# One-hot table staging: one three-slot ring for high and low parts, with low parts kept in DRAM from block 1 for blocks 2 and 3

A Trainium2 kernel in raw Bass, reviewed for correctness before it was run.

## The reference

~~~python
import numpy as np
import jax
import jax.numpy as jnp
def _softmax(x, axis=-1):
    return jax.nn.softmax(x, axis=axis)
def _gelu(x):
    return jax.nn.gelu(x, approximate=True)
def _silu(x):
    return jax.nn.silu(x)
def _sigmoid(x):
    return jax.nn.sigmoid(x)
def _layernorm(x, axis=-1, eps=1e-05):
    m = jnp.mean(x, axis=axis, keepdims=True)
    v = jnp.var(x, axis=axis, keepdims=True)
    return (x - m) / jnp.sqrt(v + eps)
def _scatter_add(tgt, idx, src, axis=0):
    return tgt.at[idx].add(src)
def _segment_sum(src, seg, n):
    return jax.ops.segment_sum(src, seg, n)
kernel_name = 'mk_dlrm_tower_d1_rec_r8_e3bb91'
def setup_inputs(seed: int=0):
    np.random.seed(seed)
    _w = jnp.asarray
    def _rec_inputs():
        import jax
        import jax.numpy as jnp
        _tk = jax.random.key(seed)
        ids = jnp.stack([jax.random.randint(jax.random.fold_in(_tk, 200 + f), (2048,), 0, v, jnp.int32) for f, v in enumerate([125000, 12500, 12500, 1000, 1000, 12500, 1250, 12500, 12500, 1000, 1250, 12500, 12500, 1000, 1000, 12500, 1250, 1000, 1250, 12500, 1000, 1000, 1000, 1000, 1000, 1000])], axis=1)
        tbl_0 = 0.05 * jax.random.normal(jax.random.fold_in(_tk, 500 + 0), (125000, 128), jnp.float32)
        tbl_1 = 0.05 * jax.random.normal(jax.random.fold_in(_tk, 500 + 1), (12500, 128), jnp.float32)
        tbl_2 = 0.05 * jax.random.normal(jax.random.fold_in(_tk, 500 + 2), (12500, 128), jnp.float32)
        tbl_3 = 0.05 * jax.random.normal(jax.random.fold_in(_tk, 500 + 3), (1000, 128), jnp.float32)
        tbl_4 = 0.05 * jax.random.normal(jax.random.fold_in(_tk, 500 + 4), (1000, 128), jnp.float32)
        tbl_5 = 0.05 * jax.random.normal(jax.random.fold_in(_tk, 500 + 5), (12500, 128), jnp.float32)
        tbl_6 = 0.05 * jax.random.normal(jax.random.fold_in(_tk, 500 + 6), (1250, 128), jnp.float32)
        tbl_7 = 0.05 * jax.random.normal(jax.random.fold_in(_tk, 500 + 7), (12500, 128), jnp.float32)
        tbl_8 = 0.05 * jax.random.normal(jax.random.fold_in(_tk, 500 + 8), (12500, 128), jnp.float32)
        tbl_9 = 0.05 * jax.random.normal(jax.random.fold_in(_tk, 500 + 9), (1000, 128), jnp.float32)
        tbl_10 = 0.05 * jax.random.normal(jax.random.fold_in(_tk, 500 + 10), (1250, 128), jnp.float32)
        tbl_11 = 0.05 * jax.random.normal(jax.random.fold_in(_tk, 500 + 11), (12500, 128), jnp.float32)
        tbl_12 = 0.05 * jax.random.normal(jax.random.fold_in(_tk, 500 + 12), (12500, 128), jnp.float32)
        tbl_13 = 0.05 * jax.random.normal(jax.random.fold_in(_tk, 500 + 13), (1000, 128), jnp.float32)
        tbl_14 = 0.05 * jax.random.normal(jax.random.fold_in(_tk, 500 + 14), (1000, 128), jnp.float32)
        tbl_15 = 0.05 * jax.random.normal(jax.random.fold_in(_tk, 500 + 15), (12500, 128), jnp.float32)
        tbl_16 = 0.05 * jax.random.normal(jax.random.fold_in(_tk, 500 + 16), (1250, 128), jnp.float32)
        tbl_17 = 0.05 * jax.random.normal(jax.random.fold_in(_tk, 500 + 17), (1000, 128), jnp.float32)
        tbl_18 = 0.05 * jax.random.normal(jax.random.fold_in(_tk, 500 + 18), (1250, 128), jnp.float32)
        tbl_19 = 0.05 * jax.random.normal(jax.random.fold_in(_tk, 500 + 19), (12500, 128), jnp.float32)
        tbl_20 = 0.05 * jax.random.normal(jax.random.fold_in(_tk, 500 + 20), (1000, 128), jnp.float32)
        tbl_21 = 0.05 * jax.random.normal(jax.random.fold_in(_tk, 500 + 21), (1000, 128), jnp.float32)
        tbl_22 = 0.05 * jax.random.normal(jax.random.fold_in(_tk, 500 + 22), (1000, 128), jnp.float32)
        tbl_23 = 0.05 * jax.random.normal(jax.random.fold_in(_tk, 500 + 23), (1000, 128), jnp.float32)
        tbl_24 = 0.05 * jax.random.normal(jax.random.fold_in(_tk, 500 + 24), (1000, 128), jnp.float32)
        tbl_25 = 0.05 * jax.random.normal(jax.random.fold_in(_tk, 500 + 25), (1000, 128), jnp.float32)
        _rk = jax.random.fold_in(_tk, 7)
        r_bottom_output = -0.000520686 + 1.00062 * jax.random.normal(jax.random.fold_in(_rk, 101), (2048, 128), jnp.float32)
        W_top1 = 0.0456912 * jax.random.normal(jax.random.fold_in(_tk, 801), (479, 512), jnp.float32)
        W_top2 = 0.0441942 * jax.random.normal(jax.random.fold_in(_tk, 802), (512, 256), jnp.float32)
        W_top3 = 0.0625 * jax.random.normal(jax.random.fold_in(_tk, 803), (256, 1), jnp.float32)
        b_top1 = jnp.zeros((512,), jnp.float32)
        b_top2 = jnp.zeros((256,), jnp.float32)
        return (r_bottom_output, ids, tbl_0, tbl_1, tbl_2, tbl_3, tbl_4, tbl_5, tbl_6, tbl_7, tbl_8, tbl_9, tbl_10, tbl_11, tbl_12, tbl_13, tbl_14, tbl_15, tbl_16, tbl_17, tbl_18, tbl_19, tbl_20, tbl_21, tbl_22, tbl_23, tbl_24, tbl_25, W_top1, b_top1, W_top2, b_top2, W_top3)
    r_bottom_output, ids, tbl_0, tbl_1, tbl_2, tbl_3, tbl_4, tbl_5, tbl_6, tbl_7, tbl_8, tbl_9, tbl_10, tbl_11, tbl_12, tbl_13, tbl_14, tbl_15, tbl_16, tbl_17, tbl_18, tbl_19, tbl_20, tbl_21, tbl_22, tbl_23, tbl_24, tbl_25, W_top1, b_top1, W_top2, b_top2, W_top3 = _rec_inputs()
    def _L0_rec_setup():
        import jax, jax.numpy as jnp
        import numpy as np
        NUM_FEATURES = 27
        _TRIU_I, _TRIU_J = np.triu_indices(NUM_FEATURES, k=1)
        key = jax.random.key(seed)
        k1, k2 = jax.random.split(key)
        bottom_output = jax.random.normal(k1, (2048, 128), dtype=jnp.float32)
        embeddings = jax.random.normal(k2, (2048, 26, 128), dtype=jnp.float32)
        return {'bottom_output': bottom_output, 'embeddings': embeddings}
    _L0_rec_all = _L0_rec_setup()
    _L0_rec_in = {k: v for k, v in _L0_rec_all.items() if k in ()}
    del _L0_rec_all
    return {'r_bottom_output': r_bottom_output, 'ids': ids, 'tbl_0': tbl_0, 'tbl_1': tbl_1, 'tbl_2': tbl_2, 'tbl_3': tbl_3, 'tbl_4': tbl_4, 'tbl_5': tbl_5, 'tbl_6': tbl_6, 'tbl_7': tbl_7, 'tbl_8': tbl_8, 'tbl_9': tbl_9, 'tbl_10': tbl_10, 'tbl_11': tbl_11, 'tbl_12': tbl_12, 'tbl_13': tbl_13, 'tbl_14': tbl_14, 'tbl_15': tbl_15, 'tbl_16': tbl_16, 'tbl_17': tbl_17, 'tbl_18': tbl_18, 'tbl_19': tbl_19, 'tbl_20': tbl_20, 'tbl_21': tbl_21, 'tbl_22': tbl_22, 'tbl_23': tbl_23, 'tbl_24': tbl_24, 'tbl_25': tbl_25, 'W_top1': W_top1, 'b_top1': b_top1, 'W_top2': W_top2, 'b_top2': b_top2, 'W_top3': W_top3}
def reference(r_bottom_output, ids, tbl_0, tbl_1, tbl_2, tbl_3, tbl_4, tbl_5, tbl_6, tbl_7, tbl_8, tbl_9, tbl_10, tbl_11, tbl_12, tbl_13, tbl_14, tbl_15, tbl_16, tbl_17, tbl_18, tbl_19, tbl_20, tbl_21, tbl_22, tbl_23, tbl_24, tbl_25, W_top1, b_top1, W_top2, b_top2, W_top3):
    import jax
    import jax.numpy as jnp
    def _L0_rec_ref(bottom_output, embeddings):
        import jax, jax.numpy as jnp
        import numpy as np
        NUM_FEATURES = 27
        _TRIU_I, _TRIU_J = np.triu_indices(NUM_FEATURES, k=1)
        all_emb = jnp.concatenate([bottom_output[:, None, :], embeddings], axis=1)
        gram = jnp.einsum('bfd,bgd->bfg', all_emb, all_emb)
        return gram[:, _TRIU_I, _TRIU_J]
    e = jnp.stack([tbl_0[ids[:, 0]], tbl_1[ids[:, 1]], tbl_2[ids[:, 2]], tbl_3[ids[:, 3]], tbl_4[ids[:, 4]], tbl_5[ids[:, 5]], tbl_6[ids[:, 6]], tbl_7[ids[:, 7]], tbl_8[ids[:, 8]], tbl_9[ids[:, 9]], tbl_10[ids[:, 10]], tbl_11[ids[:, 11]], tbl_12[ids[:, 12]], tbl_13[ids[:, 13]], tbl_14[ids[:, 14]], tbl_15[ids[:, 15]], tbl_16[ids[:, 16]], tbl_17[ids[:, 17]], tbl_18[ids[:, 18]], tbl_19[ids[:, 19]], tbl_20[ids[:, 20]], tbl_21[ids[:, 21]], tbl_22[ids[:, 22]], tbl_23[ids[:, 23]], tbl_24[ids[:, 24]], tbl_25[ids[:, 25]]], axis=1)
    z = _L0_rec_ref(r_bottom_output, e)
    z = z.reshape(z.shape[0], -1)
    h = jnp.concatenate([z, r_bottom_output], axis=1)
    h = jnp.maximum(h @ W_top1 + b_top1, 0.0)
    h = jnp.maximum(h @ W_top2 + b_top2, 0.0)
    y = h @ W_top3
    return y
_drawn_inputs = setup_inputs
def setup_inputs(seed=0):
    import zlib
    import numpy as np
    out = dict(_drawn_inputs(seed))
    spreads = {'b_top1': (0.0, 0.1), 'b_top2': (0.0, 0.1)}
    factors = {}
    for name, (base, spread) in spreads.items():
        noise = np.random.default_rng([zlib.crc32(name.encode()), seed]).standard_normal(out[name].shape)
        drawn = base * np.exp(spread * noise) if base else spread * noise
        out[name] = jnp.asarray(drawn.astype(out[name].dtype))
    for name, factor in factors.items():
        out[name] = (out[name] * factor).astype(out[name].dtype)
    return out
~~~

## The kernel before

This version passed the check below.

~~~python
from contextlib import ExitStack
import concourse.bass as bass
from concourse import mybir
P = 128
D = 128
BATCH = 2048
TABLES = 26
SLOTS = TABLES + 1
BLOCK_TILES = 4
TILES = BATCH // P
BLOCKS = TILES // BLOCK_TILES
BLOCK = P * BLOCK_TILES
HIDDEN1, HIDDEN2 = 512, 256
M1, M2 = HIDDEN1 // P, HIDDEN2 // P
ONEHOT = [3, 4, 9, 13, 14, 17, 20, 21, 22, 23, 24]
LOOKUPS = (9, 10, 10, 9)
ALWAYS = min(LOOKUPS)
ONEHOT_ROWS = 1000
CHUNKS = 8
ACT_CHUNK = 5
DVE_PARTS = CHUNKS - 1
ROW_PARTS = ONEHOT_ROWS // CHUNKS
EVEN_PARTS = ROW_PARTS // 16 * 16
GATHERED = [f for f in range(TABLES) if f not in ONEHOT] + ONEHOT[:ALWAYS - 1:-1]
NG = TABLES - ALWAYS
SLOT_TABLES = GATHERED + ONEHOT[:ALWAYS]
SLOT_OF = [1 + SLOT_TABLES.index(f) for f in ONEHOT]
GROUP = 4
ROWS_RING = 2
FIRST_TILES = 2
HIGH_RING = 2
LOW_RING = 4
WANTED_RING = 3
PACK = 4
GRAM = SLOTS - 1
RUN = P // PACK
WIDE = PACK * GRAM
BANK = 512
BANK_GROUPS = 4
CHUNK_GROUPS = 2 * BANK_GROUPS
TILE_CHUNKS = RUN // CHUNK_GROUPS
FEATURE_RING = 5
PRODUCTS_RING = 2
LAST_ROW = (PACK - 1) * SLOTS + GRAM
PARTS = [(b, 0, BLOCK_TILES) for b in range(BLOCKS - 1)] + [(BLOCKS - 1, 0, 2), (BLOCKS - 1, 2, BLOCK_TILES)]
PAIR_TILES = 3
TRIPLES = [(24, 26), (21, 24), (18, 20), (15, 18), (12, 14), (9, 11), (6, 8), (3, 5), (1, 2)]
assert sum(n for _, n in TRIPLES) == P and all(n >= g + 2 for g, n in TRIPLES[:-1])
FIRST_ROW = [sum(n for _, n in TRIPLES[:i]) for i in range(len(TRIPLES))]
K1 = PAIR_TILES + 1
F32 = mybir.dt.float32
F32R = mybir.dt.float32r
I32 = mybir.dt.int32
ALU = mybir.AluOpType
ACT = mybir.ActivationFunctionType
def groups_of(t):
    n = TABLES - LOOKUPS[t // BLOCK_TILES]
    return [min(GROUP, n - g) for g in range(0, n, GROUP)]
LENGTH = {"lookup": 41, "gram": 16, "layer1": 27, "layer2": 52, "output": 10, "turn": 5}
GATHER_LENGTH = 13
GATHER_START = 60
def products_and_lookups():
    def gram(t):
        return [("gram", t, j) for j in range(TILE_CHUNKS)]
    def with_layers(t, part):
        g = gram(t)
        l = [("layer1", part, m) for m in range(M1)]
        return [g[0], l[0], g[1], *l[1:], g[2], ("layer2", part, 0), g[3], ("output", part, 0)]
    def spread(some, others):
        steps, taken = [], 0
        for i, step in enumerate(some):
            steps.append(step)
            upto = (i + 1) * len(others) // len(some)
            steps += others[taken:upto]
            taken = upto
        return steps
    def lookups(b):
        return [("lookup", b, i) for i in range(LOOKUPS[b])]
    steps = lookups(0)
    for b in range(BLOCKS - 1):
        t = b * BLOCK_TILES
        steps += gram(t)
        steps += with_layers(t + 1, b - 1) if b else gram(t + 1)
        some = lookups(b + 1)
        steps += gram(t + 2) + some[:2] + spread(some[2:-3], gram(t + 3)) + some[-3:]
    t, last = TILES - BLOCK_TILES, len(PARTS) - 1
    steps += gram(t) + with_layers(t + 1, last - 2) + gram(t + 2)
    for part in (last - 1, last):
        steps += [("layer1", part, m) for m in range(M1)] + [("layer2", part, 0), ("output", part, 0)]
        steps += gram(t + 3) if part < last else []
    return steps
def order():
    turns = [("turn", t, g) for t in range(TILES) for g in range(len(groups_of(t)))]
    steps, now, gathered = [], 0, GATHER_START
    grams = 0
    def turn():
        nonlocal now, gathered
        step = turns.pop(0)
        gathered += groups_of(step[1])[step[2]] * GATHER_LENGTH
        now = max(now, gathered) + LENGTH["turn"]
        steps.append(step)
    def rows_are_there():
        t, g = turns[0][1:]
        return t < grams // TILE_CHUNKS + FEATURE_RING and gathered + groups_of(t)[g] * GATHER_LENGTH <= now
    for step in products_and_lookups():
        if turns and rows_are_there():
            turn()
        while step[0] == "gram" and turns and turns[0][1] <= step[1]:
            turn()
        steps.append(step)
        now += LENGTH[step[0]]
        grams += step[0] == "gram"
    return steps
ORDER = order()
LOOKUP_STEPS = [step for step in ORDER if step[0] == "lookup"]
def accumulations():
    number = {}
    for kind, b, i in ORDER:
        if kind in ("lookup", "layer1", "output"):
            number[kind, b, i] = len(number)
        if kind == "layer2":
            for m in range(M2):
                number[kind, b, m] = len(number)
    return number
FILL = accumulations()
PAIRS_AFTER = {("lookup", b + 1, LOOKUPS[b + 1] - 2): b for b in range(BLOCKS - 1)}
PAIRS_AFTER["gram", TILES - 2, 1] = len(PARTS) - 2
def lookup_number(b, i):
    return sum(LOOKUPS[:b]) + i
def follows_layers(n):
    at = ORDER.index(LOOKUP_STEPS[n])
    before = ORDER.index(LOOKUP_STEPS[n - 1])
    return any(kind == "layer2" for kind, _, _ in ORDER[before:at])
def lookup_after_layers(b):
    at = ORDER.index(("layer2", b, 0))
    later = [n for n, step in enumerate(LOOKUP_STEPS) if ORDER.index(step) > at]
    return later[0] if later else None
def dlrm_tower(nc, xT, ids, onehot_ids, row_numbers, gathered, onehot_tables, w1, b1, w2, b2, w3, square, out):
    with ExitStack() as ctx:
        def sb(name, shape, dt=F32):
            return ctx.enter_context(nc.sbuf_tensor(name, shape, dt))
        def sb_as(raw_name, name, shape):
            with nc.sbuf_tensor(raw_name, shape, F32) as raw:
                pass
            return raw, sb(name, shape, F32R)
        def psum(name, shape):
            return ctx.enter_context(nc.psum_tensor(name, shape, F32))
        def sem(name):
            return ctx.enter_context(nc.semaphore(name))
        identity = sb("identity", [P, P])
        index = sb("index", [P, TILES, NG], I32)
        rows = sb("rows", [P, ROWS_RING, NG, D])
        features = sb("features", [P, FEATURE_RING, P // 2, SLOTS, 2])
        bottom = sb("bottom", [P, BLOCK])
        bottom_hi = sb("bottom_hi", [P, BLOCK], F32R)
        bottom_lo = sb("bottom_lo", [P, BLOCK], F32R)
        row_number = sb("row_number", [P, CHUNKS + 2])
        distance = sb("distance", [P, BLOCK])
        table_hi = sb("table_hi", [P, HIGH_RING, CHUNKS, D], F32R)
        table_raw, table_lo = sb_as("table_raw", "table_lo", [P, LOW_RING, CHUNKS, D])
        wanted = sb("wanted", [P, WANTED_RING, BLOCK], I32)
        products = sb("products", [P, PRODUCTS_RING, PACK, GRAM, RUN])
        pairs_hi = sb("pairs_hi", [P, BLOCK_TILES, PACK, PAIR_TILES, RUN], F32R)
        pairs, pairs_lo = sb_as("pairs", "pairs_lo", [P, BLOCK_TILES, PACK, PAIR_TILES, RUN])
        w1_hi = sb("w1_hi", [P, K1, HIDDEN1], F32R)
        w1_raw, w1_lo = sb_as("w1_raw", "w1_lo", [P, K1, HIDDEN1])
        w2_hi = sb("w2_hi", [P, M1, HIDDEN2], F32R)
        w2_raw, w2_lo = sb_as("w2_raw", "w2_lo", [P, M1, HIDDEN2])
        b1_sb = sb("b1_sb", [P, M1])
        b2_sb = sb("b2_sb", [P, M2])
        w3_sb = sb("w3_sb", [P, M2])
        h1_and, onehot = sb_as("h1", "onehot", [P, CHUNKS, BLOCK])
        h1 = h1_and[:, M1:2 * M1]
        h1_hi = onehot[:, 0:M1]
        h1_lo = onehot[:, M1:2 * M1]
        h2 = [pairs[:, :, :, 1 + m, :] for m in range(M2)]
        y_sb = sb("y_sb", [1, BLOCK])
        turned = psum("turned", [P, 2, GROUP, P])
        gram = psum("gram", [P, 2, 2, BANK])
        acc = psum("acc", [P, 2, BLOCK])
        index_landed = [sem(f"index_landed{h}") for h in range(2)]
        rows_landed = [[sem(f"rows_landed{r}_{g}") for g in range(-(-NG // GROUP))] for r in range(ROWS_RING)]
        bottom_landed = sem("bottom_landed")
        raw_landed = [sem(f"raw_landed{r}") for r in range(LOW_RING)]
        wanted_landed = [sem(f"wanted_landed{r}") for r in range(WANTED_RING)]
        w1_landed = sem("w1_landed")
        w2_landed = sem("w2_landed")
        small_landed = sem("small_landed")
        row_number_landed = sem("row_number_landed")
        square_landed = [sem(f"square_landed{r}") for r in range(PRODUCTS_RING)]
        pairs_landed = sem("pairs_landed")
        out_landed = sem("out_landed")
        identity_zero = sem("identity_zero")
        identity_ready = sem("identity_ready")
        transposed = sem("transposed")
        grammed = sem("grammed")
        onehot_used = sem("onehot_used")
        accumulated = sem("accumulated")
        turned_out = sem("turned_out")
        act_products = sem("act_products")
        acc_out = sem("acc_out")
        table_high = sem("table_high")
        distance_ready = sem("distance_ready")
        act_chunk_ready = sem("act_chunk_ready")
        weights_high = sem("weights_high")
        dve_products = sem("dve_products")
        table_split = sem("table_split")
        onehot_ready = sem("onehot_ready")
        weights_split = sem("weights_split")
        slot0_ready = sem("slot0_ready")
        bottom_high = sem("bottom_high")
        bottom_split = sem("bottom_split")
        pairs_high = sem("pairs_high")
        pairs_split = sem("pairs_split")
        h1_high = sem("h1_high")
        h1_split = sem("h1_split")
        ACT_CHUNKS = (1, 3)
        DVE_CHUNKS = tuple(j for j in range(TILE_CHUNKS) if j not in ACT_CHUNKS)
        def landings(ring, n):
            return 16 * (n // ring + 1)
        def groups_before(t):
            return sum(len(groups_of(s)) for s in range(t))
        def rows_count(t, g):
            return 16 * sum(groups_of(s)[g] for s in range(t % ROWS_RING, t + 1, ROWS_RING) if g < len(groups_of(s)))
        def chunks_taken(chunks, n):
            return sum(j % TILE_CHUNKS in chunks for j in range(n))
        def pieces(b):
            at = b * BLOCK_TILES % FEATURE_RING
            n = min(BLOCK_TILES, FEATURE_RING - at)
            return [(at, 0, n)] + ([(0, n, BLOCK_TILES - n)] if n < BLOCK_TILES else [])
        def slot_of(at, tiles, slot):
            return features[:, at:at + tiles, :, slot, :]
        def tiles(part, of):
            return of[:, PARTS[part][1]:PARTS[part][2]]
        def samples(part, of):
            return of[:, PARTS[part][1] * P:PARTS[part][2] * P]
        def width(part):
            return P * (PARTS[part][2] - PARTS[part][1])
        def at_least(eng, semaphore, count):
            if count > 0:
                eng.wait_ge(semaphore, count)
        def load_table(eng, n, i):
            of = onehot_tables[i].rearrange("(p c) d -> p c d", c=CHUNKS)
            for at in (slice(0, EVEN_PARTS), slice(EVEN_PARTS, ROW_PARTS)):
                eng.dma_start(table_raw[at, n % LOW_RING], of[at]).then_inc(raw_landed[n % LOW_RING], 16)
        def store_place(eng, t, s):
            b, q = divmod(t, BLOCK_TILES)
            eng.dma_start(square[b % 2, q, s],
                          products[SLOTS * s:SLOTS * s + GRAM, t % PRODUCTS_RING, s].rearrange("f g t -> f (g t)")
                          ).then_inc(square_landed[t % PRODUCTS_RING], 16)
        def load_triple(eng, part, i):
            (g, n), row, (b, first, end) = TRIPLES[i], FIRST_ROW[i], PARTS[part]
            eng.dma_start(pairs[row:row + n, first:end].rearrange("f q s k t -> f (q s) (k t)"),
                          square[b % 2, first:end, :, 0:n, (g - 1) * RUN:(g - 1 + PAIR_TILES) * RUN].rearrange(
                              "q s f n -> f (q s) n")).then_inc(pairs_landed, 16)
        block = ctx.enter_context(nc.Block())
        @block.sync
        def _(sp):
            def load_raw(n):
                b, i = LOOKUP_STEPS[n][1:]
                if n >= LOW_RING:
                    sp.wait_ge(accumulated, FILL[LOOKUP_STEPS[n - LOW_RING]] + 1)
                load_table(sp, n, i)
            def load_wanted(n):
                b, i = LOOKUP_STEPS[n][1:]
                if n >= WANTED_RING:
                    sp.wait_ge(onehot_ready, (n - WANTED_RING + 1) * DVE_PARTS)
                    sp.wait_ge(act_chunk_ready, n - WANTED_RING + 1)
                sp.dma_start(wanted[:, n % WANTED_RING, :],
                             onehot_ids[i:i + 1, b * BLOCK:(b + 1) * BLOCK].to_broadcast([P, BLOCK])
                             ).then_inc(wanted_landed[n % WANTED_RING], 16)
            def load_bottom(b):
                at_least(sp, bottom_split, b)
                sp.dma_start(bottom[:], xT[:, b * BLOCK:(b + 1) * BLOCK]).then_inc(bottom_landed, 16)
            def load_index(part):
                tiles = slice(0, FIRST_TILES) if part == 0 else slice(FIRST_TILES, TILES)
                sp.dma_start(index[:, tiles], ids[:, tiles]).then_inc(index_landed[part], 16)
            def store_products(t):
                sp.wait_ge(act_products, chunks_taken(ACT_CHUNKS, (t + 1) * TILE_CHUNKS))
                sp.wait_ge(dve_products, chunks_taken(DVE_CHUNKS, (t + 1) * TILE_CHUNKS))
                for s in range(PACK):
                    store_place(sp, t, s)
            def load_pairs(part):
                b, first, end = PARTS[part]
                for t in range(b * BLOCK_TILES + end - PRODUCTS_RING, b * BLOCK_TILES + end):
                    sp.wait_ge(square_landed[t % PRODUCTS_RING], (t // PRODUCTS_RING + 1) * PACK * 16)
                if part:
                    sp.wait_ge(acc_out, FILL["output", part - 1, 0] + 1)
                for i in range(len(TRIPLES)):
                    load_triple(sp, part, i)
            load_index(0)
            load_wanted(0)
            sp.dma_start(row_number[:], row_numbers).then_inc(row_number_landed, 16)
            load_raw(1)
            load_wanted(1)
            load_raw(2)
            load_index(1)
            load_wanted(2)
            load_raw(3)
            for kind, x, y in ORDER:
                if kind == "lookup":
                    n = lookup_number(x, y)
                    if n + WANTED_RING < len(LOOKUP_STEPS):
                        load_wanted(n + WANTED_RING)
                    if n + LOW_RING < len(LOOKUP_STEPS):
                        load_raw(n + LOW_RING)
                    if (x, y) == (0, 3):
                        load_bottom(0)
                if kind == "gram":
                    b, q = divmod(x, BLOCK_TILES)
                    if (x, y) == (0, 0):
                        sp.dma_start(w1_raw[:], w1).then_inc(w1_landed, 16)
                        sp.dma_start(w2_raw[:], w2).then_inc(w2_landed, 16)
                        for to, of in ((b1_sb, b1), (b2_sb, b2), (w3_sb, w3)):
                            sp.dma_start(to[:], of).then_inc(small_landed, 16)
                    if b < BLOCKS - 1 and (q, y) == (2, 0):
                        load_bottom(b + 1)
                    if y == TILE_CHUNKS - 1:
                        store_products(x)
                if (kind, x, y) in PAIRS_AFTER:
                    load_pairs(PAIRS_AFTER[kind, x, y])
                if (kind, x, y) == ("gram", TILES - 1, TILE_CHUNKS - 1):
                    load_pairs(len(PARTS) - 1)
            sp.wait_ge(out_landed, 16 * len(PARTS))
        @block.gpsimd
        def _(pool):
            pool.memset(identity[:], 0.0).then_inc(identity_zero, 1)
            pool.wait_ge(identity_zero, 1)
            pool.affine_select(out=identity[:], in_=identity[:], compare_op=ALU.not_equal, fill=1.0,
                               base=0, pattern=[[-1, P]], channel_multiplier=1).then_inc(identity_ready, 1)
            for t in range(TILES):
                if t in (0, FIRST_TILES):
                    pool.wait_ge(index_landed[0 if t == 0 else 1], 16)
                for g, size in enumerate(groups_of(t)):
                    if t >= ROWS_RING:
                        before = t - ROWS_RING
                        if g == 0:
                            pool.wait_ge(transposed, groups_before(before) + 2)
                        if g == 2:
                            pool.wait_ge(transposed, groups_before(before + 1))
                    for f in range(GROUP * g, GROUP * g + size):
                        pool.indirect_dma_start(
                            out=rows[:, t % ROWS_RING, f, :], out_offset=None, in_=gathered[f],
                            in_offset=bass.IndirectOffsetOnAxis(ap=index[:, t, f:f + 1], axis=0),
                        ).then_inc(rows_landed[t % ROWS_RING][g], 16)
        @block.tensor
        def _(pe):
            def lookup(b, i):
                n, fill = lookup_number(b, i), FILL["lookup", b, i]
                at_least(pe, acc_out, fill - 1)
                pe.wait_ge(table_split, n + 1)
                for c in range(CHUNKS):
                    if c != ACT_CHUNK:
                        pe.wait_ge(onehot_ready, n * DVE_PARTS + c + (1 if c < ACT_CHUNK else 0))
                    else:
                        pe.wait_ge(act_chunk_ready, n + 1)
                    to, of = acc[:, fill % 2, :], onehot[0:ROW_PARTS, c, :]
                    pe.matmul(to, table_hi[0:ROW_PARTS, n % HIGH_RING, c, :], of, start=(c == 0), stop=False)
                    last = pe.matmul(to, table_lo[0:ROW_PARTS, n % LOW_RING, c, :], of,
                                     start=False, stop=(c == CHUNKS - 1))
                    if c < CHUNKS - 1:
                        last.then_inc(onehot_used, 1)
                last.then_inc(accumulated, 1)
            def turn(t, g):
                n = groups_before(t) + g
                pe.wait_ge(rows_landed[t % ROWS_RING][g], rows_count(t, g))
                at_least(pe, turned_out, n - 1)
                for i in range(groups_of(t)[g]):
                    last = pe.transpose(turned[:, n % 2, i, :], rows[:, t % ROWS_RING, GROUP * g + i, :], identity[:])
                last.then_inc(transposed, 1)
            def gram_chunk(t, j):
                b, n = t // BLOCK_TILES, t * TILE_CHUNKS + j
                if j == 0:
                    pe.wait_ge(turned_out, groups_before(t + 1))
                    if t % BLOCK_TILES == 0:
                        pe.wait_ge(acc_out, FILL["lookup", b, LOOKUPS[b] - 1] + 1)
                        pe.wait_ge(slot0_ready, b + 1)
                at_least(pe, act_products, chunks_taken(ACT_CHUNKS, n - 1))
                at_least(pe, dve_products, chunks_taken(DVE_CHUNKS, n - 1))
                for i in range(CHUNK_GROUPS):
                    at = (i % BANK_GROUPS) * WIDE
                    a, e = divmod(j * CHUNK_GROUPS + i, 2)
                    of = features[:, t % FEATURE_RING, a * PACK:(a + 1) * PACK, :, e]
                    last = pe.matmul(gram[0:PACK * SLOTS, n % 2, i // BANK_GROUPS, at:at + WIDE],
                                     of.rearrange("d s f -> d (s f)"), of[:, :, 1:SLOTS], start=True, stop=True)
                last.then_inc(grammed, 1)
            def product(to, w_hi, w_lo, x_hi, x_lo, first, last):
                pe.matmul(to, w_hi, x_hi, start=first, stop=False)
                pe.matmul(to, w_hi, x_lo, start=False, stop=False)
                return pe.matmul(to, w_lo, x_hi, start=False, stop=last)
            def layer1(part, m):
                fill, at = FILL["layer1", part, m], slice(m * P, (m + 1) * P)
                to = acc[:, fill % 2, 0:width(part)]
                if m == 0:
                    pe.wait_ge(bottom_split, PARTS[part][0] + 1)
                    if part == 0:
                        pe.wait_ge(weights_split, 2)
                pe.wait_ge(acc_out, fill - 1)
                product(to, w1_hi[:, PAIR_TILES, at], w1_lo[:, PAIR_TILES, at],
                        samples(part, bottom_hi), samples(part, bottom_lo), True, False)
                for k in range(PAIR_TILES):
                    if m == 0:
                        pe.wait_ge(pairs_split, part * PAIR_TILES + k + 1)
                    last = product(to, w1_hi[:, k, at], w1_lo[:, k, at], tiles(part, pairs_hi)[:, :, :, k, :],
                                   tiles(part, pairs_lo)[:, :, :, k, :], False, k == PAIR_TILES - 1)
                last.then_inc(accumulated, 1)
            def layer2(part):
                fill, n = FILL["layer2", part, 0], width(part)
                pe.wait_ge(acc_out, fill)
                at = [slice(m * P, (m + 1) * P) for m in range(M2)]
                for k, m in [(k, m) for ks in (range(M1 - 1), (M1 - 1,)) for m in range(M2) for k in ks]:
                    if m == 0:
                        pe.wait_ge(h1_split, part * M1 + k + 1)
                    last = product(acc[:, (fill + m) % 2, 0:n], w2_hi[:, k, at[m]], w2_lo[:, k, at[m]],
                                   h1_hi[:, k, 0:n], h1_lo[:, k, 0:n], k == 0, k == M1 - 1)
                    if k == M1 - 1:
                        last.then_inc(accumulated, 1)
            def output_layer(part):
                fill = FILL["output", part, 0]
                pe.wait_ge(acc_out, max(fill - 1, FILL["layer2", part, M2 - 1] + 1))
                if part == 0:
                    pe.wait_ge(small_landed, 3 * 16)
                for k in range(M2):
                    last = pe.matmul(acc[0:1, fill % 2, 0:width(part)], w3_sb[:, k:k + 1], tiles(part, h2[k]),
                                     start=(k == 0), stop=(k == M2 - 1))
                last.then_inc(accumulated, 1)
            pe.wait_ge(identity_ready, 1)
            for kind, x, y in ORDER:
                if kind == "lookup":
                    lookup(x, y)
                elif kind == "turn":
                    turn(x, y)
                elif kind == "gram":
                    gram_chunk(x, y)
                elif kind == "layer1":
                    layer1(x, y)
                elif kind == "layer2":
                    layer2(x)
                else:
                    output_layer(x)
        def take_products(copy, t, j):
            first, n = j * CHUNK_GROUPS, t * TILE_CHUNKS + j
            return copy(
                products[0:LAST_ROW, t % PRODUCTS_RING, :, :, first:first + CHUNK_GROUPS].rearrange(
                    "f s g (k t) -> f (s g) k t", k=2),
                gram[0:LAST_ROW, n % 2, :, 0:BANK_GROUPS * WIDE].rearrange("f k (t n) -> f n k t", n=WIDE))
        @block.scalar
        def _(act):
            def turned_group(t, g):
                n, size = groups_before(t) + g, groups_of(t)[g]
                if g == 0 and t >= FEATURE_RING:
                    act.wait_ge(grammed, (t - FEATURE_RING + 1) * TILE_CHUNKS)
                act.wait_ge(transposed, n + 1)
                nc.scalar.copy(
                    features[:, t % FEATURE_RING, :, 1 + GROUP * g:1 + GROUP * g + size, :].rearrange("d u f e -> d f u e"),
                    turned[:, n % 2, 0:size, :].rearrange("d f (u e) -> d f u e", e=2)).then_inc(turned_out, 1)
            def products_out(t, j):
                act.wait_ge(grammed, t * TILE_CHUNKS + j + 1)
                at_least(act, square_landed[t % PRODUCTS_RING], (t // PRODUCTS_RING) * PACK * 16)
                take_products(nc.scalar.copy, t, j).then_inc(act_products, 1)
            def table_high_part(n):
                act.wait_ge(raw_landed[n % LOW_RING], 2 * landings(LOW_RING, n))
                if n >= HIGH_RING:
                    act.wait_ge(accumulated, FILL[LOOKUP_STEPS[n - HIGH_RING]] + 1)
                nc.scalar.copy(table_hi[0:ROW_PARTS, n % HIGH_RING], table_raw[0:ROW_PARTS, n % LOW_RING]).then_inc(
                    table_high, 1)
            def act_chunk(n):
                act.wait_ge(wanted_landed[n % WANTED_RING], landings(WANTED_RING, n))
                at_least(act, act_chunk_ready, n)
                nc.scalar.activation(distance[0:ROW_PARTS], wanted[0:ROW_PARTS, n % WANTED_RING], ACT.Abs,
                                     bias=row_number[0:ROW_PARTS, CHUNKS:CHUNKS + 1]).then_inc(distance_ready, 1)
                act.wait_ge(distance_ready, n + 1)
                if n and not follows_layers(n):
                    act.wait_ge(onehot_used, (n - 1) * DVE_PARTS + ACT_CHUNK + 1)
                nc.scalar.activation(onehot[0:ROW_PARTS, ACT_CHUNK, :], distance[0:ROW_PARTS], ACT.Relu,
                                     scale=-1.0, bias=row_number[0:ROW_PARTS, CHUNKS + 1:CHUNKS + 2]).then_inc(
                                         act_chunk_ready, 1)
            def looked_up(b, i):
                fill = FILL["lookup", b, i]
                act.wait_ge(accumulated, fill + 1)
                if i == 0 and b:
                    act.wait_ge(grammed, ((b + 1) * BLOCK_TILES - FEATURE_RING) * TILE_CHUNKS)
                for at, first, n in pieces(b):
                    last = nc.scalar.copy(slot_of(at, n, SLOT_OF[i]), acc[:, fill % 2, first * P:(first + n) * P].rearrange(
                        "d (q u e) -> d q u e", u=P // 2, e=2))
                last.then_inc(acc_out, 1)
            def relu1(part, m):
                fill, n = FILL["layer1", part, m], width(part)
                act.wait_ge(accumulated, fill + 1)
                nc.scalar.activation(h1[:, m, 0:n], acc[:, fill % 2, 0:n], ACT.Relu,
                                     bias=b1_sb[:, m:m + 1]).then_inc(acc_out, 1)
            def relu2(part):
                for m in range(M2):
                    fill = FILL["layer2", part, m]
                    act.wait_ge(accumulated, fill + 1)
                    nc.scalar.activation(tiles(part, h2[m]), acc[:, fill % 2, 0:width(part)].rearrange(
                        "d (q s t) -> d q s t", s=PACK, t=RUN), ACT.Relu, bias=b2_sb[:, m:m + 1]).then_inc(acc_out, 1)
            def output(part):
                fill, (b, first, end) = FILL["output", part, 0], PARTS[part]
                act.wait_ge(accumulated, fill + 1)
                at_least(act, out_landed, 16 * part)
                nc.scalar.copy(y_sb[:, 0:width(part)].rearrange("o (q a s e) -> o q s a e", q=end - first, s=PACK, e=2),
                               acc[0:1, fill % 2, 0:width(part)].rearrange("o (q s a e) -> o q s a e", q=end - first, s=PACK, e=2)
                               ).then_inc(acc_out, 1)
                act.wait_ge(acc_out, fill + 1)
                at = b * BLOCK + first * P
                act.dma_start(out[:, at:at + width(part)], y_sb[:, 0:width(part)]).then_inc(out_landed, 16)
            load_table(act, 0, 0)
            table_high_part(0)
            act.wait_ge(row_number_landed, 16)
            act_chunk(0)
            table_high_part(1)
            for kind, x, y in ORDER:
                if kind == "lookup":
                    n = lookup_number(x, y)
                    if n + 1 < len(LOOKUP_STEPS) and not follows_layers(n + 1):
                        act_chunk(n + 1)
                    looked_up(x, y)
                    if n + 2 < len(LOOKUP_STEPS):
                        table_high_part(n + 2)
                elif kind == "turn":
                    turned_group(x, y)
                elif kind == "gram":
                    if y in ACT_CHUNKS:
                        products_out(x, y)
                    if (x, y) == (1, 0):
                        act.wait_ge(w1_landed, 16)
                        nc.scalar.copy(w1_hi[:], w1_raw[:]).then_inc(weights_high, 1)
                    if (x, y) == (1, 2):
                        act.wait_ge(w2_landed, 16)
                        nc.scalar.copy(w2_hi[:], w2_raw[:]).then_inc(weights_high, 1)
                elif kind == "layer1":
                    if (x, y) == (0, 0):
                        act.wait_ge(small_landed, 3 * 16)
                    relu1(x, y)
                elif kind == "layer2":
                    relu2(x)
                    after = lookup_after_layers(x)
                    if after is not None:
                        act_chunk(after)
                else:
                    output(x)
        @block.vector
        def _(dve):
            def table_low_part(n):
                dve.wait_ge(table_high, n + 1)
                at = slice(0, ROW_PARTS)
                dve.tensor_tensor(table_lo[at, n % LOW_RING], table_raw[at, n % LOW_RING], table_hi[at, n % HIGH_RING],
                                  ALU.subtract).then_inc(table_split, 1)
            def build(n):
                dve.wait_ge(wanted_landed[n % WANTED_RING], landings(WANTED_RING, n))
                for c in range(CHUNKS):
                    if c == ACT_CHUNK:
                        continue
                    if n and not follows_layers(n):
                        if c < CHUNKS - 1:
                            dve.wait_ge(onehot_used, (n - 1) * DVE_PARTS + c + 1)
                        else:
                            dve.wait_ge(accumulated, FILL[LOOKUP_STEPS[n - 1]] + 1)
                    dve.tensor_scalar(onehot[0:ROW_PARTS, c, :], wanted[0:ROW_PARTS, n % WANTED_RING, :],
                                      row_number[0:ROW_PARTS, c:c + 1], None, ALU.is_equal).then_inc(onehot_ready, 1)
            def fill_slot0(b):
                dve.wait_ge(bottom_landed, 16 * (b + 1))
                at_least(dve, grammed, ((b + 1) * BLOCK_TILES - FEATURE_RING) * TILE_CHUNKS)
                of = bottom[:].rearrange("d (q s a e) -> d q a s e", q=BLOCK_TILES, s=PACK, e=2)
                for q in range(BLOCK_TILES):
                    tile = features[:, (b * BLOCK_TILES + q) % FEATURE_RING, :, 0, :]
                    last = dve.tensor_copy(tile.rearrange("d (a s) e -> d a s e", s=PACK), of[:, q])
                last.then_inc(slot0_ready, 1)
            def split_bottom(b):
                if b:
                    dve.wait_ge(accumulated, FILL["layer1", b - 1, M1 - 1] + 1)
                dve.tensor_copy(bottom_hi[:], bottom[:]).then_inc(bottom_high, 1)
                dve.wait_ge(bottom_high, b + 1)
                dve.tensor_tensor(bottom_lo[:], bottom[:], bottom_hi[:], ALU.subtract).then_inc(bottom_split, 1)
            def products_out(t, j):
                dve.wait_ge(grammed, t * TILE_CHUNKS + j + 1)
                at_least(dve, square_landed[t % PRODUCTS_RING], (t // PRODUCTS_RING) * PACK * 16)
                take_products(dve.tensor_copy, t, j).then_inc(dve_products, 1)
            def split_pairs(part):
                dve.wait_ge(pairs_landed, (part + 1) * len(TRIPLES) * 16)
                for k in range(PAIR_TILES):
                    raw, hi, lo = (tiles(part, of)[:, :, :, k, :] for of in (pairs, pairs_hi, pairs_lo))
                    dve.tensor_copy(hi, raw).then_inc(pairs_high, 1)
                    dve.wait_ge(pairs_high, part * PAIR_TILES + k + 1)
                    dve.tensor_tensor(lo, raw, hi, ALU.subtract).then_inc(pairs_split, 1)
            def split_h1(part, m):
                n = width(part)
                dve.wait_ge(acc_out, FILL["layer1", part, m] + 1)
                dve.tensor_copy(h1_hi[:, m, 0:n], h1[:, m, 0:n]).then_inc(h1_high, 1)
                dve.wait_ge(h1_high, part * M1 + m + 1)
                dve.tensor_tensor(h1_lo[:, m, 0:n], h1[:, m, 0:n], h1_hi[:, m, 0:n], ALU.subtract).then_inc(h1_split, 1)
            dve.wait_ge(row_number_landed, 16)
            build(0)
            table_low_part(0)
            for kind, x, y in ORDER:
                if kind == "lookup":
                    n = lookup_number(x, y)
                    if n + 1 < len(LOOKUP_STEPS):
                        table_low_part(n + 1)
                        if not follows_layers(n + 1):
                            build(n + 1)
                    if y == LOOKUPS[x] - 3:
                        fill_slot0(x)
                        if x == 0:
                            split_bottom(0)
                elif kind == "gram":
                    if y in DVE_CHUNKS:
                        products_out(x, y)
                    if (x, y) == (1, TILE_CHUNKS - 1):
                        dve.wait_ge(weights_high, 2)
                        dve.tensor_tensor(w1_lo[:], w1_raw[:], w1_hi[:], ALU.subtract).then_inc(weights_split, 1)
                        dve.tensor_tensor(w2_lo[:], w2_raw[:], w2_hi[:], ALU.subtract).then_inc(weights_split, 1)
                elif kind == "layer1":
                    if y == 0:
                        split_pairs(x)
                    split_h1(x, y)
                elif kind == "layer2":
                    dve.wait_ge(accumulated, FILL["layer2", x, M2 - 1] + 1)
                    after = lookup_after_layers(x)
                    if after is not None:
                        build(after)
                    if x < BLOCKS - 1:
                        split_bottom(x + 1)
def layer1_rows():
    import numpy as np
    feature = [0] + [1 + t for t in SLOT_TABLES]
    inputs = {}
    for f in range(SLOTS):
        for g in range(f + 1, SLOTS):
            inputs[f, g] = inputs[g, f] = len(inputs) // 2
    number = {(f, g): inputs[feature[f], feature[g]] for g in range(SLOTS) for f in range(g)}
    at = np.full((P, PAIR_TILES), -1)
    for (first, n), row in zip(TRIPLES, FIRST_ROW):
        for k in range(PAIR_TILES):
            for f in range(min(first + k, n)):
                at[row + f, k] = number.pop((f, first + k), -1)
    assert not number
    return at, len(inputs) // 2
def kernel(**inputs):
    import numpy as np
    import concourse.bacc as bacc
    from concourse.bass_utils import run_bass_kernel_spmd
    a = {name: np.asarray(v) for name, v in inputs.items()}
    at, pairs = layer1_rows()
    w1 = np.zeros((P, K1, HIDDEN1), np.float32)
    w1[:, :PAIR_TILES][at >= 0] = a["W_top1"][at[at >= 0]]
    w1[:, PAIR_TILES] = a["W_top1"][pairs:]
    row_numbers = np.arange(P * CHUNKS, dtype=np.float32).reshape(P, CHUNKS)
    row_numbers = np.concatenate([row_numbers, -row_numbers[:, ACT_CHUNK:ACT_CHUNK + 1], np.ones((P, 1), np.float32)], axis=1)
    arrays = {
        "in_xT": a["r_bottom_output"].reshape(TILES, RUN // 2, PACK, 2, D).transpose(4, 0, 2, 1, 3).reshape(D, BATCH),
        "in_ids": a["ids"][:, GATHERED].reshape(TILES, P, NG).transpose(1, 0, 2),
        "in_onehot_ids": a["ids"][:, ONEHOT].T,
        "in_row_numbers": row_numbers,
        "in_w1": w1,
        "in_b1": a["b_top1"].reshape(M1, P).T,
        "in_w2": a["W_top2"].reshape(M1, P, HIDDEN2).transpose(1, 0, 2),
        "in_b2": a["b_top2"].reshape(M2, P).T,
        "in_w3": a["W_top3"].reshape(M2, P).T,
    }
    for f in range(TABLES):
        arrays[f"in_tbl_{f}"] = a[f"tbl_{f}"]
    arrays = {name: np.ascontiguousarray(x) for name, x in arrays.items()}
    nc = bacc.Bacc("TRN2", target_bir_lowering=False, num_devices=1)
    ap = {name: nc.dram_tensor(name, x.shape, mybir.dt.from_np(x.dtype), kind="ExternalInput").ap()
          for name, x in arrays.items()}
    out = nc.dram_tensor("out", (BATCH, 1), F32, kind="ExternalOutput").ap()
    square = nc.dram_tensor("square", (2, BLOCK_TILES, PACK, GRAM, GRAM * RUN), F32, kind="Internal").ap()
    dlrm_tower(nc, ap["in_xT"], ap["in_ids"], ap["in_onehot_ids"], ap["in_row_numbers"],
               [ap[f"in_tbl_{f}"] for f in GATHERED], [ap[f"in_tbl_{f}"] for f in ONEHOT],
               ap["in_w1"], ap["in_b1"], ap["in_w2"], ap["in_b2"], ap["in_w3"], square,
               out.rearrange("n o -> o n"))
    r = run_bass_kernel_spmd(nc, [arrays], core_ids=[0])
    return r.results[0]["out"]
~~~

## The change

The one-hot lookups split each table into a rounded high part and a residual, and the same tables are split again for every block of samples. The change computes residuals only in blocks 0 and 1, stores those of block 1 in an internal DRAM tensor `low`, and has blocks 2 and 3 load them back, which removes 19 subtractions from the Vector engine. In those blocks the raw table lands in `table_whole`, which shares its bytes with `table_hi`, and ScalarE rounds it in place while the residual lands in `table_raw`/`table_lo`. High and low parts now share one ring of three slots, in the same SBUF space as the old rings of two and four.

~~~diff
--- before.py
+++ after.py
@@ -27,10 +27,10 @@
 SLOT_OF = [1 + SLOT_TABLES.index(f) for f in ONEHOT]
 GROUP = 4
 ROWS_RING = 2
 FIRST_TILES = 2
-HIGH_RING = 2
-LOW_RING = 4
+TABLE_RING = 3
+KEPT_FROM = 2
 WANTED_RING = 3
 PACK = 4
 GRAM = SLOTS - 1
 RUN = P // PACK
@@ -126,17 +126,21 @@
 PAIRS_AFTER = {("lookup", b + 1, LOOKUPS[b + 1] - 2): b for b in range(BLOCKS - 1)}
 PAIRS_AFTER["gram", TILES - 2, 1] = len(PARTS) - 2
 def lookup_number(b, i):
     return sum(LOOKUPS[:b]) + i
+def is_kept(n):
+    return LOOKUP_STEPS[n][1] >= KEPT_FROM
+def leaves_low(n):
+    return LOOKUP_STEPS[n][1] == KEPT_FROM - 1
 def follows_layers(n):
     at = ORDER.index(LOOKUP_STEPS[n])
     before = ORDER.index(LOOKUP_STEPS[n - 1])
     return any(kind == "layer2" for kind, _, _ in ORDER[before:at])
 def lookup_after_layers(b):
     at = ORDER.index(("layer2", b, 0))
     later = [n for n, step in enumerate(LOOKUP_STEPS) if ORDER.index(step) > at]
     return later[0] if later else None
-def dlrm_tower(nc, xT, ids, onehot_ids, row_numbers, gathered, onehot_tables, w1, b1, w2, b2, w3, square, out):
+def dlrm_tower(nc, xT, ids, onehot_ids, row_numbers, gathered, onehot_tables, w1, b1, w2, b2, w3, square, low, out):
     with ExitStack() as ctx:
         def sb(name, shape, dt=F32):
             return ctx.enter_context(nc.sbuf_tensor(name, shape, dt))
         def sb_as(raw_name, name, shape):
@@ -155,10 +159,10 @@
         bottom_hi = sb("bottom_hi", [P, BLOCK], F32R)
         bottom_lo = sb("bottom_lo", [P, BLOCK], F32R)
         row_number = sb("row_number", [P, CHUNKS + 2])
         distance = sb("distance", [P, BLOCK])
-        table_hi = sb("table_hi", [P, HIGH_RING, CHUNKS, D], F32R)
-        table_raw, table_lo = sb_as("table_raw", "table_lo", [P, LOW_RING, CHUNKS, D])
+        table_whole, table_hi = sb_as("table_whole", "table_hi", [P, TABLE_RING, CHUNKS, D])
+        table_raw, table_lo = sb_as("table_raw", "table_lo", [P, TABLE_RING, CHUNKS, D])
         wanted = sb("wanted", [P, WANTED_RING, BLOCK], I32)
         products = sb("products", [P, PRODUCTS_RING, PACK, GRAM, RUN])
         pairs_hi = sb("pairs_hi", [P, BLOCK_TILES, PACK, PAIR_TILES, RUN], F32R)
         pairs, pairs_lo = sb_as("pairs", "pairs_lo", [P, BLOCK_TILES, PACK, PAIR_TILES, RUN])
@@ -180,9 +184,11 @@
         acc = psum("acc", [P, 2, BLOCK])
         index_landed = [sem(f"index_landed{h}") for h in range(2)]
         rows_landed = [[sem(f"rows_landed{r}_{g}") for g in range(-(-NG // GROUP))] for r in range(ROWS_RING)]
         bottom_landed = sem("bottom_landed")
-        raw_landed = [sem(f"raw_landed{r}") for r in range(LOW_RING)]
+        raw_landed = [sem(f"raw_landed{r}") for r in range(TABLE_RING)]
+        low_landed = [sem(f"low_landed{r}") for r in range(TABLE_RING)]
+        low_left = [sem(f"low_left{r}") for r in range(TABLE_RING)]
         wanted_landed = [sem(f"wanted_landed{r}") for r in range(WANTED_RING)]
         w1_landed = sem("w1_landed")
         w2_landed = sem("w2_landed")
         small_landed = sem("small_landed")
@@ -238,12 +244,21 @@
             return P * (PARTS[part][2] - PARTS[part][1])
         def at_least(eng, semaphore, count):
             if count > 0:
                 eng.wait_ge(semaphore, count)
+        def low_loads(n):
+            return 2 * 16 * sum(is_kept(m) for m in range(n % TABLE_RING, n + 1, TABLE_RING))
+        def low_stores(n):
+            return 2 * 16 * sum(leaves_low(m) for m in range(n % TABLE_RING, n + 1, TABLE_RING))
+        def by_engines(eng, to, of, landed):
+            for at in (slice(0, EVEN_PARTS), slice(EVEN_PARTS, ROW_PARTS)):
+                eng.dma_start(to[at], of[at]).then_inc(landed, 16)
         def load_table(eng, n, i):
-            of = onehot_tables[i].rearrange("(p c) d -> p c d", c=CHUNKS)
-            for at in (slice(0, EVEN_PARTS), slice(EVEN_PARTS, ROW_PARTS)):
-                eng.dma_start(table_raw[at, n % LOW_RING], of[at]).then_inc(raw_landed[n % LOW_RING], 16)
+            r = n % TABLE_RING
+            to = table_whole if is_kept(n) else table_raw
+            by_engines(eng, to[:, r], onehot_tables[i].rearrange("(p c) d -> p c d", c=CHUNKS), raw_landed[r])
+            if is_kept(n):
+                by_engines(eng, table_raw[:, r], low[i], low_landed[r])
         def store_place(eng, t, s):
             b, q = divmod(t, BLOCK_TILES)
             eng.dma_start(square[b % 2, q, s],
                           products[SLOTS * s:SLOTS * s + GRAM, t % PRODUCTS_RING, s].rearrange("f g t -> f (g t)")
@@ -257,11 +272,19 @@
         @block.sync
         def _(sp):
             def load_raw(n):
                 b, i = LOOKUP_STEPS[n][1:]
-                if n >= LOW_RING:
-                    sp.wait_ge(accumulated, FILL[LOOKUP_STEPS[n - LOW_RING]] + 1)
+                if n >= TABLE_RING:
+                    sp.wait_ge(accumulated, FILL[LOOKUP_STEPS[n - TABLE_RING]] + 1)
+                    if leaves_low(n - TABLE_RING):
+                        sp.wait_ge(low_left[n % TABLE_RING], low_stores(n - TABLE_RING))
+                if is_kept(n):
+                    left = LOOKUP_STEPS.index(("lookup", KEPT_FROM - 1, i))
+                    sp.wait_ge(low_left[left % TABLE_RING], low_stores(left))
                 load_table(sp, n, i)
+            def leave_low(n):
+                sp.wait_ge(table_split, n + 1)
+                by_engines(sp, low[LOOKUP_STEPS[n][2]], table_raw[:, n % TABLE_RING], low_left[n % TABLE_RING])
             def load_wanted(n):
                 b, i = LOOKUP_STEPS[n][1:]
                 if n >= WANTED_RING:
                     sp.wait_ge(onehot_ready, (n - WANTED_RING + 1) * DVE_PARTS)
@@ -295,16 +318,17 @@
             load_wanted(1)
             load_raw(2)
             load_index(1)
             load_wanted(2)
-            load_raw(3)
             for kind, x, y in ORDER:
                 if kind == "lookup":
                     n = lookup_number(x, y)
+                    if leaves_low(n):
+                        leave_low(n)
                     if n + WANTED_RING < len(LOOKUP_STEPS):
                         load_wanted(n + WANTED_RING)
-                    if n + LOW_RING < len(LOOKUP_STEPS):
-                        load_raw(n + LOW_RING)
+                    if n + TABLE_RING < len(LOOKUP_STEPS):
+                        load_raw(n + TABLE_RING)
                     if (x, y) == (0, 3):
                         load_bottom(0)
                 if kind == "gram":
                     b, q = divmod(x, BLOCK_TILES)
@@ -347,17 +371,21 @@
         def _(pe):
             def lookup(b, i):
                 n, fill = lookup_number(b, i), FILL["lookup", b, i]
                 at_least(pe, acc_out, fill - 1)
-                pe.wait_ge(table_split, n + 1)
+                if is_kept(n):
+                    pe.wait_ge(table_high, n + 1)
+                    pe.wait_ge(low_landed[n % TABLE_RING], low_loads(n))
+                else:
+                    pe.wait_ge(table_split, n + 1)
                 for c in range(CHUNKS):
                     if c != ACT_CHUNK:
                         pe.wait_ge(onehot_ready, n * DVE_PARTS + c + (1 if c < ACT_CHUNK else 0))
                     else:
                         pe.wait_ge(act_chunk_ready, n + 1)
                     to, of = acc[:, fill % 2, :], onehot[0:ROW_PARTS, c, :]
-                    pe.matmul(to, table_hi[0:ROW_PARTS, n % HIGH_RING, c, :], of, start=(c == 0), stop=False)
-                    last = pe.matmul(to, table_lo[0:ROW_PARTS, n % LOW_RING, c, :], of,
+                    pe.matmul(to, table_hi[0:ROW_PARTS, n % TABLE_RING, c, :], of, start=(c == 0), stop=False)
+                    last = pe.matmul(to, table_lo[0:ROW_PARTS, n % TABLE_RING, c, :], of,
                                      start=False, stop=(c == CHUNKS - 1))
                     if c < CHUNKS - 1:
                         last.then_inc(onehot_used, 1)
                 last.then_inc(accumulated, 1)
@@ -458,12 +486,13 @@
                 act.wait_ge(grammed, t * TILE_CHUNKS + j + 1)
                 at_least(act, square_landed[t % PRODUCTS_RING], (t // PRODUCTS_RING) * PACK * 16)
                 take_products(nc.scalar.copy, t, j).then_inc(act_products, 1)
             def table_high_part(n):
-                act.wait_ge(raw_landed[n % LOW_RING], 2 * landings(LOW_RING, n))
-                if n >= HIGH_RING:
-                    act.wait_ge(accumulated, FILL[LOOKUP_STEPS[n - HIGH_RING]] + 1)
-                nc.scalar.copy(table_hi[0:ROW_PARTS, n % HIGH_RING], table_raw[0:ROW_PARTS, n % LOW_RING]).then_inc(
+                act.wait_ge(raw_landed[n % TABLE_RING], 2 * landings(TABLE_RING, n))
+                if n >= TABLE_RING:
+                    act.wait_ge(accumulated, FILL[LOOKUP_STEPS[n - TABLE_RING]] + 1)
+                of = table_whole if is_kept(n) else table_raw
+                nc.scalar.copy(table_hi[0:ROW_PARTS, n % TABLE_RING], of[0:ROW_PARTS, n % TABLE_RING]).then_inc(
                     table_high, 1)
             def act_chunk(n):
                 act.wait_ge(wanted_landed[n % WANTED_RING], landings(WANTED_RING, n))
                 at_least(act, act_chunk_ready, n)
@@ -544,9 +573,9 @@
         def _(dve):
             def table_low_part(n):
                 dve.wait_ge(table_high, n + 1)
                 at = slice(0, ROW_PARTS)
-                dve.tensor_tensor(table_lo[at, n % LOW_RING], table_raw[at, n % LOW_RING], table_hi[at, n % HIGH_RING],
+                dve.tensor_tensor(table_lo[at, n % TABLE_RING], table_raw[at, n % TABLE_RING], table_hi[at, n % TABLE_RING],
                                   ALU.subtract).then_inc(table_split, 1)
             def build(n):
                 dve.wait_ge(wanted_landed[n % WANTED_RING], landings(WANTED_RING, n))
                 for c in range(CHUNKS):
@@ -596,9 +625,10 @@
             for kind, x, y in ORDER:
                 if kind == "lookup":
                     n = lookup_number(x, y)
                     if n + 1 < len(LOOKUP_STEPS):
-                        table_low_part(n + 1)
+                        if not is_kept(n + 1):
+                            table_low_part(n + 1)
                         if not follows_layers(n + 1):
                             build(n + 1)
                     if y == LOOKUPS[x] - 3:
                         fill_slot0(x)
@@ -666,10 +696,11 @@
     ap = {name: nc.dram_tensor(name, x.shape, mybir.dt.from_np(x.dtype), kind="ExternalInput").ap()
           for name, x in arrays.items()}
     out = nc.dram_tensor("out", (BATCH, 1), F32, kind="ExternalOutput").ap()
     square = nc.dram_tensor("square", (2, BLOCK_TILES, PACK, GRAM, GRAM * RUN), F32, kind="Internal").ap()
+    low = nc.dram_tensor("low", (len(ONEHOT), ROW_PARTS, CHUNKS, D), F32, kind="Internal").ap()
     dlrm_tower(nc, ap["in_xT"], ap["in_ids"], ap["in_onehot_ids"], ap["in_row_numbers"],
                [ap[f"in_tbl_{f}"] for f in GATHERED], [ap[f"in_tbl_{f}"] for f in ONEHOT],
-               ap["in_w1"], ap["in_b1"], ap["in_w2"], ap["in_b2"], ap["in_w3"], square,
+               ap["in_w1"], ap["in_b1"], ap["in_w2"], ap["in_b2"], ap["in_w3"], square, low,
                out.rearrange("n o -> o n"))
     r = run_bass_kernel_spmd(nc, [arrays], core_ids=[0])
     return r.results[0]["out"]
~~~

## The check

The check is the build for the chip, then a run in the instruction-level simulator with its race detector on. The run must end, and the outputs must be finite and agree with the reference within bounds. The ways it can end:

A. it passes
B. a data race: two accesses to the same memory (SBUF, PSUM or DRAM) that nothing orders, a PSUM bank conflict among them
C. a semaphore race: a wait that different increments can meet, or an increment or clear that is not ordered with a wait and can change what the wait sees
D. deadlock or hang: instructions wait on each other for ever, whether the build finds the cycle, the simulator stops, or the run times out
E. NaN or inf turns up in an output or on the way
F. wrong values: finite, but they differ from the reference by more than the check allows
G. a read of memory that was never written or still holds another tile's data, or an access out of bounds
H. the build refuses the kernel: no space, an operand or instruction that the hardware rules do not allow, or a check of the builder such as low-precision accumulation
I. the chip stops the program with an error

## The review, before the run

Lookups are numbered 0–8, 9–18, 19–28 and 29–37 for the four blocks. `leaves_low` holds for 9–18 and `is_kept` for 19–37.

**Slot reuse, `table_raw`/`table_lo`.** `load_raw(n)` overwrites slot n%3 after `accumulated` reaches lookup n-3.
- If n-3 was split, PE had waited on `table_split`, which follows DVE's wait on `table_high`. That covers ScalarE's read, DVE's read and write, and PE's read.
- The new reader is the store to `low`. It starts after `sp.wait_ge(table_split, n + 1)`.
- For loads 12–21, `leaves_low(n - TABLE_RING)` adds a wait on `low_left`. The boundary loads 19, 20 and 21, after stores 16, 17 and 18, are included.

**Slot reuse, `table_whole`/`table_hi`.** The first DMA into it is load 19. PE's read of lookup 16 is covered by `accumulated`, and DVE's read by `table_split` before PE. From lookup 22 on, the previous user was kept, so PE waited on `table_high` and the in-place ScalarE copy is finished. ScalarE waits on `raw_landed` and on `accumulated` of n-3.

**DRAM `low`.** Block 1 writes i = 0..9, block 2 reads 0..9 and block 3 reads 0..8, so every row read was written. The pieces 0:112 and 112:125 match in store and load, and DVE wrote exactly 125 partitions. The load waits on `low_left[left % TABLE_RING]` with `low_stores(left)`. For lookup 19, `left` is 9 and the wait is 32. For lookup 28, `left` is 18 and the wait is 128.

**Semaphore counts.**
- `raw_landed` gains 32 per lookup on its slot, kept or not, and the wait is `2 * landings(TABLE_RING, n)`.
- `low_landed` gains 32 per kept lookup, and `low_loads(n)` counts the same residue class. The next increments on a slot come only after `accumulated` of the previous kept lookup, which follows PE's wait.
- `low_left` gains 32 per stored lookup. SP waits for store n in the same ORDER step, inside `load_raw(n + 3)`. No two stores on one slot overlap, and later waits on older totals are already met.
- `table_split` stops at 19, and nobody waits for more: its waits are for lookups up to 18 only. `table_high` still rises once per lookup, in order.

**Deadlock.** SP's new wait in `leave_low(n)` needs DVE's `table_low_part(n)`, which comes one lookup step earlier. The `load_wanted(n + 3)` that follows already needed `build(n)`, which DVE runs later still, so the wait adds no new dependency. Load n+3 is issued in step n after lookup n. ScalarE needs it in step n+1, and nothing SP waits for before issuing it depends on that step. At the start, slots 0, 1 and 2 are loaded, and load 3 waits only for lookup 0. The `load_pairs` waits concern product stores and layers that come earlier in ORDER.

**Build.** The rings take 3+3 slots of 4 KiB per partition, against 2+4 before. There are about 57 semaphores, and the Trainium skill overview gives 256. No use of `HIGH_RING` or `LOW_RING` remains, and the argument order with `low` matches the call. Both DMAs of `low` use the F32 view, so nothing casts on SP's queue; the Trainium skill's DMA page gives casting to GpSimd only.

**Numerics.** The residual stored is the already rounded F32R result, so the round trip keeps its bits. The in-place copy gives the same high part as before. The in-place aliasing follows `sb_as`, which already served `table_lo`, `w1_lo` and `onehot`.

**Safe and unchanged.** PSUM banks, one-hot building, pairs and layers are unchanged. Dropping `table_low_part` for kept lookups leaves `build` with all its own waits.

**Least trusted place.** PE's F32R operand `table_lo` is filled by DMA through the F32 handle in blocks 2 and 3, with no rounding instruction after it. A builder check on F32R producers might object. However, the same bytes already had F32 DMA writers and a DVE F32R writer in the passing version, so what a static check sees is unchanged.

Chances: A 92%, B 2%, C 1.5%, D 1.5%, E 0.3%, F 0.7%, G 0.5%, H 1.2%, I 0.3%.

Forecast: A

## The result

The version read memory that it had not written, or went out of bounds.

~~~text
RuntimeError: Attempt to read data for sbuf tensor table_raw (id: 17) accessed memory that's potentially conflicting with
  - table_lo (line 145, 
~~~

## The repair

A later version passed the same check. Against the failing version:

~~~diff
--- before.py
+++ after.py
@@ -257,7 +257,7 @@
             to = table_whole if is_kept(n) else table_raw
             by_engines(eng, to[:, r], onehot_tables[i].rearrange("(p c) d -> p c d", c=CHUNKS), raw_landed[r])
             if is_kept(n):
-                by_engines(eng, table_raw[:, r], low[i], low_landed[r])
+                by_engines(eng, table_lo[:, r].bitcast(F32), low[i], low_landed[r])
         def store_place(eng, t, s):
             b, q = divmod(t, BLOCK_TILES)
             eng.dma_start(square[b % 2, q, s],
@@ -283,7 +283,7 @@
                 load_table(sp, n, i)
             def leave_low(n):
                 sp.wait_ge(table_split, n + 1)
-                by_engines(sp, low[LOOKUP_STEPS[n][2]], table_raw[:, n % TABLE_RING], low_left[n % TABLE_RING])
+                by_engines(sp, low[LOOKUP_STEPS[n][2]], table_lo[:, n % TABLE_RING].bitcast(F32), low_left[n % TABLE_RING])
             def load_wanted(n):
                 b, i = LOOKUP_STEPS[n][1:]
                 if n >= WANTED_RING:
~~~

## Which parts matter

Each of these was run through the same check:

- only the part of the repair at lines 260 to 260 (from `by_engines(eng, table_raw[:, r], low[i], low_landed[r])`) of the failing version: read memory that it had not written, or went out of bounds, as before
- only the part of the repair at lines 286 to 286 (from `by_engines(sp, low[LOOKUP_STEPS[n][2]], table_raw[:, n % TABLE_RING], `) of the failing version: read memory that it had not written, or went out of bounds ("RuntimeError: Attempt to read data for sbuf tensor table_lo (id: 18) accessed memory that's potentially conflicting with /   - table_raw (line 147, ")

## Why

`sb_as` allocates a raw tensor, frees it, and allocates a second tensor of the same shape. `table_raw` (F32) and `table_lo` (F32R) are therefore two names for the same bytes. The messages point at these two allocations. Counting lines in the failing file, 145 is the `return` in `sb` and 147 is the `with nc.sbuf_tensor(raw_name, shape, F32) as raw:` in `sb_as`.

The three failing runs fit one rule: bytes must be read through the name that last wrote them. The rule is inferred from those runs.

The version before the change kept to it. A DMA wrote `table_raw`, and ScalarE and DVE read `table_raw`. DVE then wrote `table_lo`, PE read `table_lo`, and the next DMA wrote `table_raw` again.

The change breaks the rule at two places.

**The store.** The first step with `leaves_low` is lookup 9, which is `("lookup", 1, 0)` because `LOOKUPS[0]` is 9. Its slot is 9 % 3 = 0.
- DVE's `table_low_part` writes the residual through `table_lo[at, n % LOW_RING]`, now `table_lo[at, n % TABLE_RING]`.
- SP passes `sp.wait_ge(table_split, n + 1)`.
- SP then issues `by_engines(sp, low[LOOKUP_STEPS[n][2]], table_raw[:, n % TABLE_RING], low_left[n % TABLE_RING])`.

The data is finished and the wait is right, but the read names `table_raw` while the bytes were last written as `table_lo`. That is the printed message: a read for `table_raw` conflicting with `table_lo`.

**The load.** The first kept lookup is 9 + 10 = 19, in slot 19 % 3 = 1. `by_engines(eng, table_raw[:, r], low[i], low_landed[r])` writes the residual through `table_raw`. No DVE write follows, because `if not is_kept(n + 1):` skips `table_low_part`. PE then reads `table_lo[0:ROW_PARTS, n % TABLE_RING, c, :]`. This is the same mismatch in the other direction.

**The repair.** Both lines now use `table_lo[...].bitcast(F32)`, so the store reads, and the load writes, under the name that DVE and PE use.
- With only line 260 repaired, the store still reads `table_raw`, and the check fails as before.
- With only line 286 repaired, the store passes and the message flips: a read for `table_lo` conflicting with `table_raw`. PE's matmul on a kept lookup is the read that fits, because in blocks 0 and 1 DVE is always the last writer of what is read as `table_lo`.

Both lines are needed, and the full repair passes.

The repair changes no address, size, wait or increment. It makes the declared owner agree with the data. By the code, the bytes moved are the same as before, so it satisfies the ownership check rather than correcting a value or an order.

The `bitcast(F32)` keeps the DMA on SP between two F32 operands. The Trainium skill's DMA page says that a float32r destination always casts and that casting DMAs belong to GpSimd. By that statement the load needs the bitcast. The store's float32r source would be read as float32, so it may not; no run of either form without the bitcast is shown.

The new pair `table_whole`/`table_hi` has no part in the fault. On kept lookups the DMA writes `table_whole`, ScalarE reads `table_whole` and writes `table_hi`, and PE reads `table_hi`. The ring sizes, the semaphore counts and the `low` tensor are untouched by the repair.

The printed message is cut off, so the lookup numbers above come from the code and not from the tool.

## On a chip

Probably no harm: both names cover the same bytes with 4-byte elements, and the waits on `table_split` and `low_landed` already order the accesses, so the failing version should move the same data as the repaired one. This rests on the code of `sb_as` and on a repair that changes only the names; no chip run is shown.

## The review in hindsight

The review traced the new reader, "The new reader is the store to `low`. It starts after `sp.wait_ge(table_split, n + 1)`", and closed it on ordering alone. It did not ask under which name those bytes were last written. The lines answer that: `table_low_part` writes `table_lo`, and `leave_low` reads `table_raw`.

"Both DMAs of `low` use the F32 view, so nothing casts on SP's queue" saw the very choice that failed and judged it only for casting. "The in-place aliasing follows `sb_as`, which already served `table_lo`, `w1_lo` and `onehot`" was said of the in-place copy and holds there, but the same comparison was not made for the two DMAs of `low`. In all the earlier uses each read goes through the name written last; the two new DMAs are the first to cross over.

The least trusted place, "PE's F32R operand `table_lo` is filled by DMA through the F32 handle", is one of the two faulty places, as the run with only line 286 repaired shows. The review feared a builder check on F32R producers there, and dismissed even that by what a static check sees. It did not consider a run-time check on ownership, and gave G 0.5%.

The slot reuse and semaphore counts it worked out needed no change in the repair.

## What to carry to other kernels

When two tensors are laid over the same bytes, list every write and read in time order with the tensor name used, and require each read to use the name of the last write. Correct semaphores do not answer this question. Give special care to a change that adds a reader, or removes the instruction that used to rewrite the bytes under the second name. For the two DMAs of `low` in this kernel, where only the dtype has to differ, take a bitcast view of the owning tensor instead of the other name. The view orders nothing and rounds nothing, so the waits and any rounding step are still to be checked.
